# Group-level addressing for the window scatter: four-chunk slices on ScalarE, VectorE and TensorE, with statistics completion counted per group

A Trainium2 kernel in raw Bass, reviewed for correctness before it was run.

## The reference

~~~python
import numpy as np
import jax
import jax.numpy as jnp
def _softmax(x, axis=-1):
    return jax.nn.softmax(x, axis=axis)
def _gelu(x):
    return jax.nn.gelu(x, approximate=True)
def _silu(x):
    return jax.nn.silu(x)
def _sigmoid(x):
    return jax.nn.sigmoid(x)
def _layernorm(x, axis=-1, eps=1e-05):
    m = jnp.mean(x, axis=axis, keepdims=True)
    v = jnp.var(x, axis=axis, keepdims=True)
    return (x - m) / jnp.sqrt(v + eps)
def _scatter_add(tgt, idx, src, axis=0):
    return tgt.at[idx].add(src)
def _segment_sum(src, seg, n):
    return jax.ops.segment_sum(src, seg, n)
kernel_name = 'mk_gnn_ffn_d1_gnn_r8_b1418f'
def setup_inputs(seed: int=0):
    np.random.seed(seed)
    _w = jnp.asarray
    def _rec_inputs():
        import jax
        import jax.numpy as jnp
        _gk = jax.random.key(seed)
        x = -7.329e-05 + 0.9999 * jax.random.normal(jax.random.fold_in(_gk, 1), (1250, 1024), jnp.float32)
        _s = jax.random.randint(jax.random.fold_in(_gk, 2), (10000,), 0, 1250, jnp.int32)
        _d = jax.random.randint(jax.random.fold_in(_gk, 3), (10000,), 0, 1250, jnp.int32)
        _loop = jnp.arange(1250, dtype=jnp.int32)
        src = jnp.concatenate([_s, _d, _loop])
        dst = jnp.concatenate([_d, _s, _loop])
        _o = jnp.argsort(dst, stable=True)
        src = src[_o]
        dst = dst[_o]
        edge_weight = -0.000130211 + 0.031236 * jax.random.normal(jax.random.fold_in(_gk, 12), (21250,), jnp.float32)
        return (x, src, dst, edge_weight)
    x, src, dst, edge_weight = _rec_inputs()
    def _L0_gnn_setup():
        import jax, jax.numpy as jnp
        import numpy as np
        INDIM = 1024
        OUTDIM = 1024
        NNZ = 8192
        N = 6250
        key = jax.random.key(seed)
        k1, k2, k3, k4, k5 = jax.random.split(key, 5)
        x = jax.random.normal(k1, (N, INDIM), dtype=jnp.float32)
        stdv = np.sqrt(6.0 / (INDIM + OUTDIM))
        nnz_weight = jax.random.uniform(k2, (NNZ,), dtype=jnp.float32, minval=-stdv, maxval=stdv)
        bias = jax.random.normal(k3, (OUTDIM,), dtype=jnp.float32) * 0.02
        row = jax.random.randint(k4, (NNZ,), 0, OUTDIM, dtype=jnp.int64)
        col = jax.random.randint(k5, (NNZ,), 0, INDIM, dtype=jnp.int64)
        edge_index = jnp.stack([row, col])
        return {'x': x, 'nnz_weight': nnz_weight, 'bias': bias, 'edge_index': edge_index}
    _L0_gnn_all = _L0_gnn_setup()
    _L0_gnn_in = {k: v for k, v in _L0_gnn_all.items() if k in ('bias',)}
    del _L0_gnn_all
    def _L0_ffn_setup():
        import jax, jax.numpy as jnp
        import numpy as np
        TOP_K = 2
        key = jax.random.key(seed)
        ks = jax.random.split(key, 6)
        B, T, H, E, F = (2, 256, 1024, 8, 512)
        s = 0.02
        return {'hidden_states': jax.random.normal(ks[0], (B, T, H), dtype=jnp.float32), 'router_w': jax.random.normal(ks[1], (E, H), dtype=jnp.float32) * s, 'w1': jax.random.normal(ks[2], (E, F, H), dtype=jnp.float32) * s, 'b1': jax.random.normal(ks[3], (E, F), dtype=jnp.float32) * s, 'w2': jax.random.normal(ks[4], (E, H, F), dtype=jnp.float32) * s, 'b2': jax.random.normal(ks[5], (E, H), dtype=jnp.float32) * s}
    _L0_ffn_all = _L0_ffn_setup()
    _L0_ffn_in = {k: v for k, v in _L0_ffn_all.items() if k in ('router_w', 'w1', 'b1', 'w2', 'b2')}
    del _L0_ffn_all
    return {'x': x, 'src': src, 'dst': dst, 'edge_weight': edge_weight, 'L0_gnn_bias': _L0_gnn_in['bias'], 'L0_ffn_router_w': _L0_ffn_in['router_w'], 'L0_ffn_w1': _L0_ffn_in['w1'], 'L0_ffn_b1': _L0_ffn_in['b1'], 'L0_ffn_w2': _L0_ffn_in['w2'], 'L0_ffn_b2': _L0_ffn_in['b2']}
def reference(x, src, dst, edge_weight, L0_gnn_bias, L0_ffn_router_w, L0_ffn_w1, L0_ffn_b1, L0_ffn_w2, L0_ffn_b2):
    import jax
    import jax.numpy as jnp
    def _L0_gnn_ref(x, nnz_weight, bias, edge_index):
        import jax, jax.numpy as jnp
        import numpy as np
        INDIM = 1024
        OUTDIM = 1024
        NNZ = 8192
        N = 6250
        row, col = (edge_index[0], edge_index[1])
        W = jnp.zeros((OUTDIM, INDIM), dtype=nnz_weight.dtype).at[row, col].add(nnz_weight)
        return x @ W.T + bias
    def _L0_ffn_ref(hidden_states, router_w, w1, b1, w2, b2):
        import jax, jax.numpy as jnp
        import numpy as np
        TOP_K = 2
        x = hidden_states
        router_logits = jnp.einsum('bth,eh->bte', x, router_w)
        topk_values, topk_indices = jax.lax.top_k(router_logits, TOP_K)
        topk_weights = jax.nn.softmax(topk_values.astype(jnp.float32), axis=-1).astype(x.dtype)
        h1 = jnp.einsum('bth,efh->btef', x, w1) + b1
        h1 = jax.nn.gelu(h1, approximate=False)
        expert_outputs = jnp.einsum('btef,ehf->bteh', h1, w2) + b2
        gather_idx = topk_indices[..., None]
        topk_expert_outputs = jnp.take_along_axis(expert_outputs, gather_idx, axis=2)
        mixed_output = jnp.sum(topk_expert_outputs * topk_weights[..., None], axis=2)
        return mixed_output
    edge_index = jnp.stack([src, dst])
    x = x + _L0_gnn_ref(_layernorm(x, axis=-1), edge_weight, L0_gnn_bias, edge_index)
    x = x + _L0_ffn_ref(_layernorm(x, axis=-1)[None], L0_ffn_router_w, L0_ffn_w1, L0_ffn_b1, L0_ffn_w2, L0_ffn_b2)[0]
    return x
_drawn_inputs = setup_inputs
def setup_inputs(seed=0):
    import zlib
    import numpy as np
    out = dict(_drawn_inputs(seed))
    spreads = {}
    factors = {'L0_ffn_b1': 8.0, 'L0_ffn_b2': 3.932}
    for name, (base, spread) in spreads.items():
        noise = np.random.default_rng([zlib.crc32(name.encode()), seed]).standard_normal(out[name].shape)
        drawn = base * np.exp(spread * noise) if base else spread * noise
        out[name] = jnp.asarray(drawn.astype(out[name].dtype))
    for name, factor in factors.items():
        out[name] = (out[name] * factor).astype(out[name].dtype)
    return out
~~~

## The kernel before

This version passed the check below.

Parts that the change does not touch are left out, as marked.

~~~python
from contextlib import ExitStack
import concourse.bass as bass
from concourse import mybir
ALU = mybir.AluOpType
ACT = mybir.ActivationFunctionType
AX = mybir.AxisListType
F32 = mybir.dt.float32
F16 = mybir.dt.float16
I32 = mybir.dt.int32
U32 = mybir.dt.uint32
P = 128
N = 1250
D = 1024
KB = D // P
NE = 21250
E = 8
F = 512
FB = F // P
HALF = 512
EPS = 1e-5
SCALE = 64.0
TILES = (N + P - 1) // P
LAST = N - P
REPEAT = P * TILES - N
WIN = 64
WINS = D // WIN
GRP = 4
CHUNKS = (NE + P - 1) // P
NCH = 172
FAR = 2 ** 20
BIG = 512.0
CAP = N // P * P + 2 * P
DUMP = E * CAP
TILES_MAX = (2 * N + E * (P - 1)) // P
TMAX = 32
UNITS = 8
RING = UNITS // 2
MAGIC = 0x5F3759DF
# ... lines 39 to 41 left out
class Chain:
    def __init__(self, eng, sem, per):
        self.eng, self.sem, self.per, self.base, self.n = eng, sem, per, 0, 0
    def start(self, index):
        assert self.n in (0, self.per), (self.n, self.per)
        self.base, self.n = index * self.per, 0
    def inc(self, ins):
        self.n += 1
        ins.then_inc(self.sem, 1)
    def link(self, ins):
        self.inc(ins)
        self.eng.wait_ge(self.sem, self.base + self.n)
    def link_apart(self, ins, passed):
        self.link(ins)
        self.eng.sem_inc(passed, 1)
def build_program(nc, x, src, dst, edge_w, bias, router, w1u, w2u, b1, b2, c16, c32, ci, cl, out):
    ctx = ExitStack()
    with ctx:
        def sb(name, shape, dt):
            return ctx.enter_context(nc.sbuf_tensor(name, shape, dt))
        def sem(name):
            return ctx.enter_context(nc.semaphore(name))
        lists = nc.dram_tensor("lists", [DUMP + 4 * P, 4], I32).ap()
        rows = nc.dram_tensor("rows", [N, D], I32).ap()
        acc = nc.dram_tensor("acc", [N + P, D], F32).ap()
# ... lines 67 to 70 left out
        wT = slots[:, 1]
        dst1h = slots[:, 0].rearrange("p a b c -> p (a b c)")[:, 0:NCH * WIN].rearrange("p (c n) -> p c n", n=WIN)
        late = sb("late", [P, NCH * 2 * WIN], F16)
        stat = late[:].rearrange("p (c n) -> p c n", n=2 * WIN)
        BCOLS = E * (F + D)
        brow = late[:, 0:BCOLS]
        xs = late[:, BCOLS:BCOLS + 2 * D]
        staging = sb("staging", [P, UNITS, D], F32)
        rows16 = staging[:, RING:UNITS, :].rearrange("p r n -> p (r n)").bitcast(F16).rearrange(
            "p (a h n) -> p a h n", a=2, h=2)
        ring1h = sb("ring1h", [P, 2 * GRP, D], F16)
        x1 = ring1h[:].rearrange("p r n -> p (r n)").bitcast(F32)[:, 0:2 * D].rearrange("p (r n) -> p r n", n=D)
        spare = ring1h[:, GRP:2 * GRP, :].rearrange("p r n -> p (r n)").bitcast(F32)
        quant = spare[:, 0:8 * P].rearrange("p (h q n) -> p h q n", h=2, q=4)
        b12 = spare[0:12, 0:D].bitcast(F16).rearrange("p (a n) -> p a n", a=2)
        tt = spare[0:1, D:D + 2 * TMAX * E].rearrange("p (a i e) -> p a i e", a=2, e=E)
        xin = sb("xin", [P, 2, D], F32)
        xb = sb("xb", [P, 2, D], F32)
        yout = xb[:, 0]
        hgelu = xb[:, 1, 0:F]
        hsplit = xb[:, 1].bitcast(F16)[:, 2 * F:4 * F].rearrange("p (s n) -> p s n", s=2)
        biasb = sb("biasb", [P, D], F32)
        xln = sb("xln", [P, D], F32)
        xln2 = sb("xln2", [P, D], F32)
        wsum = xln2[:]
        row1 = rows16[:, 0]
        row2 = rows16[:, 1]
        xTs = sb("xTs", [P, 3, 2, KB, P], F16)
        xT = xTs[:, 0:2]
        x2T = xTs[:, 2]
        srcw = xTs[:].rearrange("p a b c d -> p (a b c d)").bitcast(F32)[:, 0:WINS * NCH].rearrange(
            "p (w c) -> p w c", w=WINS)
        xsT = x2T
        hT = xTs[:, 0]
        edge_i = xln2[:, 0:4 * P].bitcast(I32).rearrange("p (h j e) -> p h j e", h=2, j=2)
        edge_f = xln2[:, 4 * P:6 * P].rearrange("p (h e) -> p h e", h=2)
        tmp_i = xln2[:, 6 * P:8 * P].bitcast(I32).rearrange("p (h e) -> p h e", h=2)
        behind = slots[:, 0].rearrange("p a b c -> p (a b c)")[:, NCH * WIN:].bitcast(F32)
        eT = behind[:, 0:8 * P].rearrange("p (q n) -> p q n", q=4)
        whl = behind[:, 8 * P:12 * P].rearrange("p (a n) -> p a n", a=2)
        whi16 = sb("whi16", [P, 2 * P], F16)
        bmm = sb("bmm", [P, 2, 2], F32)
        touch = sb("touch", [P, 2, 2, WINS], F32)
        lohi = sb("lohi", [P, 2 * WINS], F32)
        lohiT = sb("lohiT", [2 * WINS, 1], F32)
        wrow = sb("wrow", [1, 6, WINS], F32)
        wtab = sb("wtab", [1, 5, WINS], I32)
        wlow = row2[0:WIN, 1, :].bitcast(F32)
        brow12 = row2[0:12, 0, :].bitcast(F32)
        rw = sb("rw", [P, KB, E], F32)
        rws = sb("rws", [P, KB, 2 * E], F16)
        bn6 = sb("bn6", [P, 2, 2, 6], F32)
        mv = sb("mv", [P, 2, 2], F32)
        nwt = sb("nwt", [P, 5, 2], F32)
        ab0 = sb("ab0", [P, 2, 2], F32)
        ab = sb("ab", [P, 2, 2, 2], F32)
        logit = sb("logit", [P, 2, E], F32)
        m8 = sb("m8", [P, 8], F32)
        i8 = sb("i8", [P, 8], U32)
        idf = sb("idf", [P, 2], F32)
        nb = sb("nb", [P, 1], F32)
        ex = sb("ex", [P, 1], F32)
# ... lines 133 to 148 left out
        psA = ctx.enter_context(nc.psum_tensor("psA", [P, 2, HALF], F32))
        psT = ctx.enter_context(nc.psum_tensor("psT", [P, 2, KB, P], F16))
        psW = ctx.enter_context(nc.psum_tensor("psW", [P, 4, HALF], F32))
# ... lines 152 to 157 left out
        for name in """k32_in consts_in edges_in biases_in brow_in bcast_in pads_set brow_zero quant_done edges_turned
                       parts_done dst1h_done wtab_done range_turned range_done range_row stat_done group_done
                       win_merged dve_passed pool_passed act_passed low_brought wsplit_done xln_done hi1_done lo1_done xb_done t1_done t1_copied
                       gnn_done x1_done stats_done xln2_done hi2_done lo2_done t2_done t2_copied router_done
# ... lines 162 to 167 left out
        S = s
        src1h_ready = [sem(f"src1h_ready{g}") for g in range(GRP)]
        src1h_used = [sem(f"src1h_used{g}") for g in range(GRP)]
        x_in = [sem(f"x_in{h}") for h in range(2)]
        x1_out = [sem(f"x1_out{h}") for h in range(2)]
# ... lines 173 to 178 left out
        ones2 = k16[:, H_ONE2:H_ONE2 + P]
        iota1 = k16[:, H_IOTA:H_IOTA + D]
        scale_col = k32[:, S_SC:S_SC + 1]
        ident32 = k32[:, S_ID:S_ID + P]
# ... lines 183 to 274 left out
        def _(pool):
# ... lines 276 to 298 left out
            low1(1, 1)
            with pool.Fori(0, WINS // 2) as j:
                split_block(j)
            def scatter(t, h):
# ... lines 303 to 305 left out
                for c in range(2):
                    pool.indirect_dma_start(
                        lists, bass.IndirectOffsetOnAxis(ap=slot_i[:, h, c:c + 1], axis=0), ent[:, h, c, :], None
                    ).then_inc(listed[h], 16)
            def gnn_tile(t, h):
# ... lines 311 to 327 left out
            def gather(i):
# ... lines 329 to 335 left out
                pool.sem_inc(S["pool_passed"], 1)
                pool.indirect_dma_start(xs.bitcast(I32), None, rows, bass.IndirectOffsetOnAxis(ap=gidx[:, 0:1], axis=0)
                                        ).then_inc(S["xs_in"], 16)
            for h in range(2):
# ... lines 340 to 347 left out
            def add_rows(i):
# ... lines 349 to 351 left out
                pool.wait_ge(S["dest_done"], i + 1)
                pool.wait_ge(S["y_done"], i + 1)
                pool.sem_inc(S["pool_passed"], 1)
                pool.indirect_dma_start(acc, bass.IndirectOffsetOnAxis(ap=dest_i[:, 0:1], axis=0), yout, None,
                                        compute_op=ALU.add).then_inc(S["y_added"], 16)
            with pool.Fori(0, last) as i:
                gather(i + 3)
                add_rows(i)
            add_rows(last)
        @block.scalar
        def _(act):
            def norm1(t, h, scales):
                if known(t, 1):
                    act.wait_ge(S["lo1_done"], t)
                act.activation(xln[:], xin[:, h, :], ACT.Identity, bias=scales[:, 1:2], scale=scales[:, 0:1]
                               ).then_inc(S["xln_done"], 1)
                act.wait_ge(S["xln_done"], t + 1)
                if known(t, 2):
                    act.wait_ge(S["t1_done"], t - 1)
                act.copy(row1[:, h, 0:D], xln[:]).then_inc(S["hi1_done"], 1)
            for h in range(2):
                act.dma_start(xin[:, h, :], x[h * P:(h + 1) * P, :]).then_inc(x_in[h], 16)
            act.dma_start(biasb[:], bias.to_broadcast([P, D])).then_inc(S["bcast_in"], 16)
            act.wait_ge(S["stats_done"], 1)
            norm1(0, 0, ab0[:, 0])
            norm1(1, 1, ab0[:, 1])
            act.wait_ge(S["parts_done"], 1)
            act.wait_ge(S["dst1h_done"], 1)
            act.wait_ge(S["wtab_done"], 1)
            def stat_group(g):
                for k in range(GRP):
                    c = g * GRP + k
                    one = dst1h[:, bass.ds(c, 1), :].rearrange("p a n -> p (a n)")
                    to = stat[:, bass.ds(c, 1), :].rearrange("p a n -> p (a n)")
                    act.activation(to[:, 0:WIN], one, ACT.Copy, scale=whl[:, 0, bass.ds(c, 1)])
                    ins = act.activation(to[:, WIN:2 * WIN], one, ACT.Copy, scale=whl[:, 1, bass.ds(c, 1)])
                    ins.then_inc(S["stat_done"], 1)
            def stats_for(w):
                begin = act.value_load(wtab[0:1, 3, bass.ds(w, 1)], min_val=0, max_val=NCH // GRP)
                end = act.value_load(wtab[0:1, 4, bass.ds(w, 1)], min_val=0, max_val=NCH // GRP)
                with act.If(end > begin):
                    with act.Fori(begin, end) as g:
                        stat_group(within(g, 0, NCH // GRP - 1))
            def bring_low(w, h):
                groups = act.value_load(wtab[0:1, 1, bass.ds(w, 1)], min_val=2, max_val=NCH // GRP)
                before = act.value_load(wtab[0:1, 2, bass.ds(w, 1)], min_val=0, max_val=WINS * NCH // GRP)
                act.wait_ge(src1h_used[GRP - 1], before + groups + 2)
                if not (isinstance(w, int) and w == 0):
                    act.wait_ge(S["win_merged"], w)
                act.copy(wlow, psW[WIN:2 * WIN, 2 * h:2 * h + 2, :].rearrange("p a n -> p (a n)")
                         ).then_inc(S["low_brought"], 1)
            stats_for(0)
            stats_for(1)
            stats_for(2)
            bring_low(0, 0)
            with act.Fori(1, WINS // 2 - 1) as i:
                stats_for(2 * i + 1)
                bring_low(2 * i - 1, 1)
                stats_for(2 * i + 2)
                bring_low(2 * i, 0)
            stats_for(WINS - 1)
            for w in range(WINS - 3, WINS):
                bring_low(w, w % 2)
            def norm2(t, h, scales):
                if known(t, 1):
                    act.wait_ge(S["lo2_done"], t)
                act.activation(xln2[:], x1[:, h, :], ACT.Identity, bias=scales[:, 1:2], scale=scales[:, 0:1]
                               ).then_inc(S["xln2_done"], 1)
                act.wait_ge(S["xln2_done"], t + 1)
# ... lines 421 to 428 left out
            def gnn_tile(t, h):
# ... lines 430 to 437 left out
                if known(t, 2):
                    act.wait_ge(S["nb_done"], t - 1)
                    if known(t, 3):
                        act.wait_ge(S["gate_done"], t - 2)
                    act.activation(ex[:], m8[:, 1:2], ACT.Exp, bias=nb[:], scale=1.0 / SCALE).then_inc(S["exp_done"], 1)
                if below(t, TILES - 2):
                    norm1(t + 2, h, ab[:, h, :, 0])
            def high_unit(u):
                r = u % RING
                act.wait_ge(unit_in[r], 16 * (u // RING + 1))
                act.activation(slots[:, 0, 0, u, :], staging[:, r, :], ACT.Copy, scale=SCALE).then_inc(S["hi_done"], 1)
            for t in range(TILES + 2):
                gnn_tile(t, t % 2)
# ... lines 451 to 465 left out
            def gelu(i):
                act.wait_ge(S["l1_done"], i + 1)
                act.activation(hgelu, psH, ACT.Gelu, scale=1.0 / SCALE).then_inc(S["gelu_done"], 1)
                act.wait_ge(S["gelu_done"], i + 1)
                act.copy(hsplit[:, 0, :], hgelu).then_inc(S["hhi_done"], 1)
            def gated(i):
                act.wait_ge(S["l2_done"], i + 1)
                if not (isinstance(i, int) and i == 0):
                    act.wait_ge(S["y_added"], 16 * i)
                act.activation(yout, psA[:].rearrange("p a n -> p (a n)"), ACT.Copy,
                               scale=ents[:, bass.ds(i & 7, 1), 2:3].rearrange("p a n -> p (a n)").bitcast(F32)
                               ).then_inc(S["y_done"], 1)
            def next_weights(i, units):
                fresh = act.value_load(ftab[0:1, 2, bass.ds(i, 1)], min_val=0, max_val=1)
                e = act.value_load(ftab[0:1, 0, bass.ds(i, 1)], min_val=0, max_val=E - 1)
                with act.If(fresh * (E - 1 - e) > 0):
                    for u in units:
                        act.wait_ge(unit_in[u], 16 * e + (48 if u < RING else 16))
                        to = slots[:, bass.ds((e + 1) & 1, 1), 0, u, :].rearrange("p a n -> p (a n)")
                        act.activation(to, staging[:, u, :], ACT.Copy, scale=SCALE).then_inc(S["hi_done"], 1)
            gelu(0)
            with act.Fori(0, last) as i:
# ... lines 488 to 496 left out
        def _(dve):
# ... lines 498 to 503 left out
            def bn(src_tile, kind):
                for b in range(2):
                    c_ln.inc(dve.bn_stats(bn6[:, kind, b, :], src_tile[:, b * HALF:(b + 1) * HALF]))
            def scales(first, kinds, scale, bias):
                k = slice(first, first + kinds)
                dve.wait_ge(S["c_ln"], c_ln.base + c_ln.n)
# ... lines 510 to 513 left out
                m, y, z, q = (nwt[:, j, k] for j in range(4))
                c_ln.link(dve.tensor_scalar(m, mv[:, k, 1], EPS, None, ALU.add))
                c_ln.link(dve.tensor_scalar(y.bitcast(I32), m.bitcast(I32), -0.5, float(MAGIC), ALU.mult, ALU.add))
                c_ln.link(dve.tensor_tensor(z, m, y, ALU.mult))
                for three in (3.0, 12.0, 768.0):
# ... lines 519 to 521 left out
                    c_ln.link(dve.scalar_tensor_tensor(y, q, -three, y, ALU.add, ALU.mult))
                dve.tensor_scalar(scale, y, -1.0 / 8192, None, ALU.mult)
                dve.scalar_tensor_tensor(bias, mv[:, k, 0], 1.0 / 8192, y, ALU.mult, ALU.mult
                                         ).then_inc(S["stats_done"], 1)
# ... lines 526 to 532 left out
            L = c_edge.link
            dve.wait_ge(S["edges_in"], 16 * 9)
            dve.wait_ge(S["k32_in"], 16)
            c_edge.start(0)
            L(dve.tensor_scalar(tmp_i, edge_i[:, :, 1, :], 6, None, ALU.arith_shift_right))
            L(dve.tensor_copy(quant[:, :, 0, :], tmp_i))
            L(dve.tensor_scalar(tmp_i, edge_i[:, :, 1, :], WIN - 1, None, ALU.bitwise_and))
            c_edge.inc(dve.tensor_copy(quant[:, :, 1, :], tmp_i))
            c_edge.inc(dve.tensor_scalar(quant[:, :, 2, :], edge_i[:, :, 0, :], 1.0, None, ALU.add))
            L(dve.tensor_scalar(quant[:, :, 3, :], edge_f, SCALE, None, ALU.mult))
            dve.engine_nop().then_inc(S["quant_done"], 1)
            R = c_rng.link
            c_rng.start(0)
            c_rng.inc(dve.tensor_reduce(bmm[:, 0, :], quant[:, :, 0, :], AX.X, ALU.min))
            R(dve.tensor_reduce(bmm[:, 1, :], quant[:, :, 0, :], AX.X, ALU.max))
            wi = k32[:, S_I16:S_I16 + WINS]
            for h in range(2):
                R(dve.tensor_scalar(touch[:, h, 0, :], wi, bmm[:, 0, h:h + 1], None, ALU.is_ge))
                R(dve.scalar_tensor_tensor(touch[:, h, 1, :], wi, bmm[:, 1, h:h + 1], touch[:, h, 0, :], ALU.is_le, ALU.mult))
                R(dve.tensor_scalar(touch[:, h, 0, :], touch[:, h, 1, :], k32[:, S_CH + h:S_CH + h + 1], -BIG,
                                    ALU.mult, ALU.add))
                R(dve.tensor_scalar(touch[:, h, 1, :], touch[:, h, 1, :], k32[:, S_CH + 2 + h:S_CH + 3 + h], None, ALU.mult))
            R(dve.tensor_tensor(lohi[:].rearrange("p (a w) -> p a w", a=2), touch[:, 0], touch[:, 1], ALU.max))
            dve.engine_nop().then_inc(S["range_done"], 1)
            dve.wait_ge(S["edges_turned"], 1)
            L(dve.tensor_copy(eT, psA[:].rearrange("p a n -> p (a n)").rearrange("p (q n) -> p q n", q=4)))
            L(dve.tensor_copy(whi16[:], eT[:, 3, :]))
            L(dve.tensor_copy(whl[:, 0, :], whi16[:]))
            L(dve.tensor_tensor(whl[:, 1, :], eT[:, 3, :], whl[:, 0, :], ALU.subtract))
            dve.engine_nop().then_inc(S["parts_done"], 1)
            shape = [P, NCH, WIN]
            dve.tensor_tensor(dst1h, eT[:, 1, 0:NCH].unsqueeze(2).to_broadcast(shape),
                              k32[:, S_I64:S_I64 + WIN].unsqueeze(1).to_broadcast(shape), ALU.is_equal
                              ).then_inc(S["dst1h_done"], 1)
            filled = [0]
            def R(ins):
                c_rng.inc(ins)
                w = filled[0]
                if w < WINS:
                    c_edge.inc(dve.scalar_tensor_tensor(srcw[:, w, :], eT[:, 0, 0:NCH], float(w), eT[:, 2, 0:NCH],
                                                        ALU.is_equal, ALU.mult))
                    filled[0] += 1
                dve.wait_ge(S["c_rng"], c_rng.base + c_rng.n)
            dve.wait_ge(S["range_turned"], 1)
            R(dve.tensor_reduce(lohiT[:], psT[0:2 * WINS, 0].rearrange("p a n -> p (a n)").bitcast(F32)[:, 0:P], AX.X, ALU.max))
            dve.engine_nop().then_inc(S["range_row"], 1)
            dve.wait_ge(S["range_turned"], 2)
            R(dve.tensor_copy(wrow[:, 0:2, :].rearrange("p a w -> p (a w)"),
                              psT[0:1, 1].rearrange("p a n -> p (a n)").bitcast(F32)[:, 0:2 * WINS]))
            R(dve.scalar_tensor_tensor(wrow[:, 2, :], wrow[:, 0, :], -1.0, wrow[:, 1, :], ALU.mult, ALU.min))
            R(dve.tensor_scalar(wrow[:, 2, :], wrow[:, 2, :], float(NCH - 2 * GRP), None, ALU.min))
            R(dve.tensor_tensor(wrow[:, 3, :], wrow[:, 1, :], wrow[:, 2, :], ALU.subtract))
            R(dve.tensor_scalar(wrow[:, 3, :], wrow[:, 3, :], float(GRP - 1), None, ALU.add))
            R(dve.tensor_copy(wtab[:, 0:2, :], wrow[:, 2:4, :]))
            R(dve.tensor_scalar(wtab[:, 1, :], wtab[:, 1, :], 2, None, ALU.arith_shift_right))
            R(dve.tensor_scalar(wtab[:, 1, :], wtab[:, 1, :], 2.0, None, ALU.max))
            R(dve.tensor_copy(wrow[:, 3, :], wtab[:, 1, :]))
            R(dve.memset(wrow[:, 5, :], 1.0))
            R(dve.tensor_tensor_scan(wrow[:, 4, :], wrow[:, 5, :], wrow[:, 3, :], 0.0, ALU.mult, ALU.add))
            R(dve.tensor_tensor(wtab[:, 2, :], wrow[:, 4, :], wrow[:, 3, :], ALU.subtract))
            R(dve.scalar_tensor_tensor(wtab[:, 4, :], wtab[:, 1, :], float(GRP), wtab[:, 0, :], ALU.mult, ALU.add))
            R(dve.tensor_scalar(wtab[:, 4, :], wtab[:, 4, :], float(GRP - 1), None, ALU.add))
            R(dve.tensor_scalar(wtab[:, 4, :], wtab[:, 4, :], 2, None, ALU.arith_shift_right))
            R(dve.tensor_copy(wrow[:, 3, :], wtab[:, 4, :]))
            R(dve.tensor_tensor_scan(wrow[:, 4, :], wrow[:, 5, :], wrow[:, 3, :], 0.0, ALU.mult, ALU.max))
            R(dve.memset(wtab[:, 3, 0:1], 0))
            R(dve.tensor_copy(wtab[:, 4, :], wrow[:, 4, :]))
            R(dve.tensor_copy(wtab[:, 3, 1:WINS], wrow[:, 4, 0:WINS - 1]))
            dve.engine_nop().then_inc(S["wtab_done"], 1)
            assert filled[0] == WINS
            dve.wait_ge(S["c_edge"], c_edge.base + c_edge.n)
            dve.wait_ge(S["consts_in"], 32)
            def onehots(g, w, c):
                for k in range(GRP):
                    dve.wait_ge(src1h_used[k], g + 1)
                    dve.tensor_scalar(ring1h[:, bass.ds(GRP * (g & 1) + k, 1), :].rearrange("p a n -> p (a n)"), iota1, srcw[:, bass.ds(w, 1), bass.ds(c + k, 1)].rearrange(
                        "p a n -> p (a n)"), None, ALU.is_equal).then_inc(src1h_ready[k], 1)
            def window(w):
                first = dve.value_load(wtab[0:1, 0, bass.ds(w, 1)], min_val=0, max_val=NCH - 2 * GRP)
                groups = dve.value_load(wtab[0:1, 1, bass.ds(w, 1)], min_val=2, max_val=NCH // GRP)
                before = dve.value_load(wtab[0:1, 2, bass.ds(w, 1)], min_val=0, max_val=WINS * NCH // GRP)
                with dve.Fori(0, groups) as j:
                    onehots(before + j, w, within(first + GRP * j, 0, NCH - GRP))
            def merge(w, h):
                dve.wait_ge(S["low_brought"], w + 1)
                if h == 0 and not (isinstance(w, int) and w == 0):
                    dve.wait_ge(S["wsplit_done"], w // 2)
                dve.tensor_tensor(wsum[WIN * h:WIN * h + WIN, :],
                                  psW[0:WIN, 2 * h:2 * h + 2, :].rearrange("p a n -> p (a n)"), wlow, ALU.add
                                  ).then_inc(S["win_merged"], 1)
            window(0)
            window(1)
            merge(0, 0)
            with dve.Fori(1, WINS // 2) as i:
                window(2 * i)
                merge(2 * i - 1, 1)
                window(2 * i + 1)
                merge(2 * i, 0)
            merge(WINS - 1, 1)
            dve.wait_ge(S["biases_in"], 48)
            c_tab.start(0)
            T_ = c_tab.link
            T_(dve.tensor_scalar(rws[:, :, 0:E], rw[:], SCALE, None, ALU.mult))
            T_(dve.scalar_tensor_tensor(rws[:, :, E:2 * E], rw[:], SCALE, rws[:, :, 0:E], ALU.mult, ALU.subtract))
            T_(dve.tensor_scalar(b12[:, 0, :], brow12[:], SCALE, None, ALU.mult))
            T_(dve.scalar_tensor_tensor(b12[:, 1, :], brow12[:], SCALE, b12[:, 0, :], ALU.mult, ALU.subtract))
            dve.engine_nop().then_inc(S["rws_done"], 1)
# ... lines 640 to 661 left out
            def route(t, h):
                dve.wait_ge(S["router_done"], t + 1)
                c_rt.start(t)
                K = c_rt.link
# ... lines 666 to 668 left out
                K(dve.max_index(i8[:], m8[:], logit[:, 1, :]))
                dve.tensor_scalar(nb[:], m8[:, 0:1], -1.0 / SCALE, None, ALU.mult).then_inc(S["nb_done"], 1)
                K(dve.tensor_copy(idf[:], i8[:, 0:2]))
                c_rt.inc(dve.tensor_scalar(pick[:, 0, :], k32[:, S_I8:S_I8 + E], idf[:, 0:1], mask_col(t), ALU.is_equal, ALU.mult))
                K(dve.tensor_scalar(pick[:, 1, :], k32[:, S_I8:S_I8 + E], idf[:, 1:2], mask_col(t), ALU.is_equal, ALU.mult))
                if known(t, 1):
                    dve.wait_ge(S["rank_done"], t)
# ... lines 676 to 686 left out
            def low_unit(t):
# ... lines 688 to 690 left out
                lo = slots[:, 0, 1, bass.ds(u, 1), :].rearrange("p a n -> p (a n)")
                st = staging[:, bass.ds(u % RING, 1), :].rearrange("p a n -> p (a n)")
                dve.scalar_tensor_tensor(lo, st, SCALE, hi, ALU.mult, ALU.subtract).then_inc(S["lo_done"], 1)
            def residual(t, h):
                dve.wait_ge(S["gnn_done"], t + 1)
# ... lines 696 to 701 left out
            def gnn_tile(t, h):
# ... lines 703 to 713 left out
                if known(t, 2):
                    dve.wait_ge(S["xln_done"], t if below(t, TILES) and not isinstance(t, int) else min(t, TILES))
                    dve.wait_ge(S["xln2_done"], t - 2 if below(t, TILES + 2) and not isinstance(t, int) else t - 2)
                if one or two:
                    first = 0 if one else 1
                    kinds = 2 if one and two else 1
                    scales(first, kinds, ab[:, h, 0, first:first + kinds], ab[:, h, 1, first:first + kinds])
                if known(t, 2) and below(t, TILES):
# ... lines 722 to 732 left out
            T_(dve.tensor_copy(cnts[:, 0, :], psR[0:1, 0:E]))
            T_(dve.tensor_scalar(cnts[:, 1, :], cnts[:, 0, :], float(P - 1), None, ALU.add))
            T_(dve.tensor_copy(cnti[:, 0, :], cnts[:, 1, :]))
            T_(dve.tensor_scalar(cnti[:, 0, :], cnti[:, 0, :], 7, None, ALU.arith_shift_right))
            T_(dve.tensor_scalar(cnts[:, 2, :], cnti[:, 0, :], 1.0, None, ALU.max))
            T_(dve.memset(cnts[:, 3, :], 1.0))
            T_(dve.tensor_tensor_scan(cnts[:, 4, :], cnts[:, 3, :], cnts[:, 2, :], 0.0, ALU.mult, ALU.add))
            T_(dve.tensor_copy(fmisc[:, 1, :], cnts[:, 4, :]))
            T_(dve.tensor_scalar(fmisc[:, 2, :], cnts[:, 4, :], -1.0, None, ALU.add))
            T_(dve.tensor_tensor(fmisc[:, 0, :], cnts[:, 0, :], k32[0:1, S_EB:S_EB + E], ALU.add))
            ti = k32[0:1, S_IT:S_IT + TMAX]
# ... lines 744 to 747 left out
            T_(dve.tensor_reduce(tf[:, 1, :], tt[:, 1], AX.X, ALU.add))
            T_(dve.tensor_scalar(tf[:, 2, :], tf[:, 0, :], float(E - 1), None, ALU.min))
            T_(dve.tensor_copy(ftab[:, 0, :], tf[:, 2, :]))
            T_(dve.tensor_tensor(tf[:, 3, :], ti, tf[:, 1, :], ALU.subtract))
            T_(dve.tensor_scalar(ftab[:, 2, :], tf[:, 3, :], 0.0, None, ALU.is_equal))
            T_(dve.tensor_scalar(tf[:, 4, :], tf[:, 3, :], float(P), None, ALU.mult))
            T_(dve.scalar_tensor_tensor(ftab[:, 1, :], tf[:, 2, :], float(CAP), tf[:, 4, :], ALU.mult, ALU.add))
            dve.engine_nop().then_inc(S["table_done"], 1)
# ... lines 756 to 772 left out
                with dve.If(fresh * (E - 1 - e) > 0):
                    for u in units:
                        dve.wait_ge(S["hi_done"], UNITS * (e + 1) + u + 1)
                        base = slots[:, bass.ds((e + 1) & 1, 1), :, u, :].rearrange("p a s n -> p (a s) n")
                        dve.scalar_tensor_tensor(base[:, 1, :], staging[:, u, :], SCALE, base[:, 0, :],
                                                 ALU.mult, ALU.subtract).then_inc(S["lo_done"], 1)
            with dve.Fori(0, last) as i:
                next_weights(i, range(RING))
                split_h(i + 1)
                copy_rows(i + 2)
                next_weights(i, range(RING, UNITS))
                copy_h(i + 1)
        @block.tensor
        def _(pe):
            pe.wait_ge(S["quant_done"], 1)
            turned = psA[:].rearrange("p a n -> p (a n)").rearrange("p (q h n) -> p q h n", q=4, h=2)
            for q in range(4):
                for h in range(2):
                    ins = pe.transpose(turned[:, q, h, :], quant[:, h, q, :], ident32)
            ins.then_inc(S["edges_turned"], 1)
            pe.wait_ge(S["range_done"], 1)
            pe.transpose(psT[0:2 * WINS, 0].rearrange("p a n -> p (a n)").bitcast(F32)[:, 0:P], lohi[:], ident32
                         ).then_inc(S["range_turned"], 1)
            pe.wait_ge(S["range_row"], 1)
            pe.transpose(psT[0:1, 1].rearrange("p a n -> p (a n)").bitcast(F32)[:, 0:2 * WINS], lohiT[:],
                         ident32[0:2 * WINS, 0:2 * WINS]).then_inc(S["range_turned"], 1)
            for k in range(GRP):
                pe.sem_inc(src1h_used[k], 2)
            pe.wait_ge(S["wtab_done"], 1)
            def group(g, c, h, start):
                for k in range(GRP):
                    pe.wait_ge(S["stat_done"], c + k + 1)
                    pe.wait_ge(src1h_ready[k], g + 1)
                    st = stat[:, bass.ds(c + k, 1), :].rearrange("p a n -> p (a n)")
                    hot = ring1h[:, bass.ds(GRP * (g & 1) + k, 1), :].rearrange("p a n -> p (a n)")
                    for b in range(2):
                        ins = pe.matmul(psW[:, 2 * h + b, :], st, hot[:, b * HALF:(b + 1) * HALF],
                                        start=(start and k == 0), stop=False, skip_group_check=True)
                    ins.then_inc(src1h_used[k], 1)
            def window(w, h):
                first = pe.value_load(wtab[0:1, 0, bass.ds(w, 1)], min_val=0, max_val=NCH - 2 * GRP)
                groups = pe.value_load(wtab[0:1, 1, bass.ds(w, 1)], min_val=2, max_val=NCH // GRP)
                before = pe.value_load(wtab[0:1, 2, bass.ds(w, 1)], min_val=0, max_val=WINS * NCH // GRP)
                if not isinstance(w, int):
                    pe.wait_ge(S["win_merged"], w - 1)
                group(before, first, h, True)
                with pe.Fori(1, groups) as j:
                    group(before + j, within(first + GRP * j, 0, NCH - GRP), h, False)
            window(0, 0)
            window(1, 1)
            with pe.Fori(1, WINS // 2) as i:
                window(2 * i, 0)
                window(2 * i + 1, 1)
            def turn(rows, out_t, done):
                for part in range(2):
                    for k in range(KB):
                        ins = pe.transpose(out_t[:, part, k, :], rows[:, part * D + k * P:part * D + (k + 1) * P], ident)
                ins.then_inc(done, 1)
            def turn1(t, h):
                pe.wait_ge(S["lo1_done"], t + 1)
                if known(t, 1):
                    pe.wait_ge(S["t1_copied"], t)
                if known(t, 3):
                    pe.wait_ge(S["t2_copied"], t - 2)
                turn(row1[:, h, :], psT, S["t1_done"])
# ... lines 838 to 849 left out
            def router_mm(t):
# ... lines 851 to 853 left out
                for part in range(2):
                    for k in range(KB):
                        ins = pe.matmul(psR[:, 0:2 * E], x2T[:, part, k, :], rws[:, k, :],
                                        start=(part == 0 and k == 0), stop=(part == 1 and k == KB - 1))
                ins.then_inc(S["router_done"], 1)
            def products(t, h, blocks):
                for k in blocks:
                    for part, wpart in ((0, 0), (0, 1), (1, 0)):
                        for b in range(2):
                            ins = pe.matmul(psG[h][:, b * HALF:(b + 1) * HALF], xT[:, h, part, k, :],
                                            wT[:, wpart, k, b * HALF:(b + 1) * HALF],
                                            start=(k == 0 and part == 0 and wpart == 0), stop=(k == KB - 1 and part == 1))
                if blocks[-1] == KB - 1:
                    ins.then_inc(S["gnn_done"], 1)
            def gnn_tile(t, h):
                now = below(t, TILES)
# ... lines 870 to 886 left out
                if now:
                    products(t, h, (6, 7))
            pe.wait_ge(S["wsplit_done"], WINS // 2)
            pe.wait_ge(S["rws_done"], 1)
            turn1(0, 0)
# ... lines 892 to 902 left out
            def layer1(i, e):
# ... lines 904 to 909 left out
                for k in range(KB):
                    cols = slice((k % 2) * F, (k % 2) * F + F)
                    for part, wpart in ((0, 0), (0, 1), (1, 0)):
                        ins = pe.matmul(psH, xsT[:, part, k, :], slot[:, wpart, k // 2, cols],
                                        start=False, stop=(k == KB - 1 and part == 1))
                ins.then_inc(S["l1_done"], 1)
            def turn_h(i):
                pe.wait_ge(S["hlo_done"], i + 1)
                if not (isinstance(i, int) and i == 0):
                    pe.wait_ge(S["ht_copied"], i)
                for part in range(2):
                    for f in range(FB):
                        ins = pe.transpose(psHT[:, part, f, :], hsplit[:, part, f * P:(f + 1) * P], ident)
                ins.then_inc(S["ht_done"], 1)
            def layer2(i, e):
                pe.wait_ge(S["ht_copied"], i + 1)
# ... lines 926 to 931 left out
                for f in range(FB):
                    for part, wpart in ((0, 0), (0, 1), (1, 0)):
                        for b in range(2):
                            ins = pe.matmul(psA[:, b, :], hT[:, part, f, :], slot[:, wpart, 4 + f, b * HALF:(b + 1) * HALF],
                                            start=False, stop=(f == FB - 1 and part == 1))
                ins.then_inc(S["l2_done"], 1)
            turn_rows(0)
            layer1(0, 0)
# ... lines 940 to 980 left out
def kernel(x, src, dst, edge_weight, L0_gnn_bias, L0_ffn_router_w, L0_ffn_w1, L0_ffn_b1, L0_ffn_w2, L0_ffn_b2):
# ... lines 982 to 998 left out
    args = {name: nc.dram_tensor(name, a.shape, mybir.dt.from_np(a.dtype), kind="ExternalInput").ap()
            for name, a in arrays.items()}
    out = nc.dram_tensor("out", (N, D), F32, kind="ExternalOutput").ap()
# ... lines 1002 to 1005 left out
~~~

## The change

The sparse weight matrix is built window by window from one-hot blocks, and each engine handled four chunks with a separate run-time offset for every chunk. This version forms one four-chunk slice per operand and group, then picks the chunk with a constant index, so that fewer run-time offsets are needed. The source values are addressed through a flat view, which turns the pair of window and chunk into one offset. ScalarE now reports a whole group of statistics with one increment of `GRP`, and TensorE waits once per group.

~~~diff
--- before.py
+++ after.py
@@ -97,10 +97,10 @@
         row2 = rows16[:, 1]
         xTs = sb("xTs", [P, 3, 2, KB, P], F16)
         xT = xTs[:, 0:2]
         x2T = xTs[:, 2]
-        srcw = xTs[:].rearrange("p a b c d -> p (a b c d)").bitcast(F32)[:, 0:WINS * NCH].rearrange(
-            "p (w c) -> p w c", w=WINS)
+        srcw_flat = xTs[:].rearrange("p a b c d -> p (a b c d)").bitcast(F32)[:, 0:WINS * NCH]
+        srcw = srcw_flat.rearrange("p (w c) -> p w c", w=WINS)
         xsT = x2T
         hT = xTs[:, 0]
         edge_i = xln2[:, 0:4 * P].bitcast(I32).rearrange("p (h j e) -> p h j e", h=2, j=2)
         edge_f = xln2[:, 4 * P:6 * P].rearrange("p (h e) -> p h e", h=2)
@@ -378,15 +378,14 @@
             act.wait_ge(S["parts_done"], 1)
             act.wait_ge(S["dst1h_done"], 1)
             act.wait_ge(S["wtab_done"], 1)
             def stat_group(g):
+                one4, to4 = dst1h[:, bass.ds(GRP * g, GRP), :], stat[:, bass.ds(GRP * g, GRP), :]
+                w4 = whl[:, :, bass.ds(GRP * g, GRP)]
                 for k in range(GRP):
-                    c = g * GRP + k
-                    one = dst1h[:, bass.ds(c, 1), :].rearrange("p a n -> p (a n)")
-                    to = stat[:, bass.ds(c, 1), :].rearrange("p a n -> p (a n)")
-                    act.activation(to[:, 0:WIN], one, ACT.Copy, scale=whl[:, 0, bass.ds(c, 1)])
-                    ins = act.activation(to[:, WIN:2 * WIN], one, ACT.Copy, scale=whl[:, 1, bass.ds(c, 1)])
-                    ins.then_inc(S["stat_done"], 1)
+                    act.activation(to4[:, k, 0:WIN], one4[:, k, :], ACT.Copy, scale=w4[:, 0, k:k + 1])
+                    ins = act.activation(to4[:, k, WIN:2 * WIN], one4[:, k, :], ACT.Copy, scale=w4[:, 1, k:k + 1])
+                ins.then_inc(S["stat_done"], GRP)
             def stats_for(w):
                 begin = act.value_load(wtab[0:1, 3, bass.ds(w, 1)], min_val=0, max_val=NCH // GRP)
                 end = act.value_load(wtab[0:1, 4, bass.ds(w, 1)], min_val=0, max_val=NCH // GRP)
                 with act.If(end > begin):
@@ -602,12 +601,14 @@
             assert filled[0] == WINS
             dve.wait_ge(S["c_edge"], c_edge.base + c_edge.n)
             dve.wait_ge(S["consts_in"], 32)
             def onehots(g, w, c):
+                hot4 = ring1h[:, bass.ds(GRP * (g & 1), GRP), :]
+                src4 = srcw_flat[:, bass.ds(w * NCH + c, GRP)]
                 for k in range(GRP):
                     dve.wait_ge(src1h_used[k], g + 1)
-                    dve.tensor_scalar(ring1h[:, bass.ds(GRP * (g & 1) + k, 1), :].rearrange("p a n -> p (a n)"), iota1, srcw[:, bass.ds(w, 1), bass.ds(c + k, 1)].rearrange(
-                        "p a n -> p (a n)"), None, ALU.is_equal).then_inc(src1h_ready[k], 1)
+                    dve.tensor_scalar(hot4[:, k, :], iota1, src4[:, k:k + 1], None, ALU.is_equal
+                                      ).then_inc(src1h_ready[k], 1)
             def window(w):
                 first = dve.value_load(wtab[0:1, 0, bass.ds(w, 1)], min_val=0, max_val=NCH - 2 * GRP)
                 groups = dve.value_load(wtab[0:1, 1, bass.ds(w, 1)], min_val=2, max_val=NCH // GRP)
                 before = dve.value_load(wtab[0:1, 2, bass.ds(w, 1)], min_val=0, max_val=WINS * NCH // GRP)
@@ -799,13 +800,14 @@
             for k in range(GRP):
                 pe.sem_inc(src1h_used[k], 2)
             pe.wait_ge(S["wtab_done"], 1)
             def group(g, c, h, start):
+                st4 = stat[:, bass.ds(c, GRP), :]
+                hot4 = ring1h[:, bass.ds(GRP * (g & 1), GRP), :]
+                pe.wait_ge(S["stat_done"], c + GRP)
                 for k in range(GRP):
-                    pe.wait_ge(S["stat_done"], c + k + 1)
                     pe.wait_ge(src1h_ready[k], g + 1)
-                    st = stat[:, bass.ds(c + k, 1), :].rearrange("p a n -> p (a n)")
-                    hot = ring1h[:, bass.ds(GRP * (g & 1) + k, 1), :].rearrange("p a n -> p (a n)")
+                    st, hot = st4[:, k, :], hot4[:, k, :]
                     for b in range(2):
                         ins = pe.matmul(psW[:, 2 * h + b, :], st, hot[:, b * HALF:(b + 1) * HALF],
                                         start=(start and k == 0), stop=False, skip_group_check=True)
                     ins.then_inc(src1h_used[k], 1)
~~~

## The check

The check is the build for the chip, then a run in the instruction-level simulator with its race detector on. The run must end, and the outputs must be finite and agree with the reference within bounds. The ways it can end:

A. it passes
B. a data race: two accesses to the same memory (SBUF, PSUM or DRAM) that nothing orders, a PSUM bank conflict among them
C. a semaphore race: a wait that different increments can meet, or an increment or clear that is not ordered with a wait and can change what the wait sees
D. deadlock or hang: instructions wait on each other for ever, whether the build finds the cycle, the simulator stops, or the run times out
E. NaN or inf turns up in an output or on the way
F. wrong values: finite, but they differ from the reference by more than the check allows
G. a read of memory that was never written or still holds another tile's data, or an access out of bounds
H. the build refuses the kernel: no space, an operand or instruction that the hardware rules do not allow, or a check of the builder such as low-precision accumulation
I. the chip stops the program with an error

## The review, before the run

**`stat`: ScalarE writes, TensorE reads.** ScalarE used to add 1 to `stat_done` after each chunk. It now adds 4 after the eighth activation, with `ins.then_inc(S["stat_done"], GRP)`. The total is still four per group.

Groups on ScalarE are aligned to four chunks, while TensorE's `c` starts at `wtab[0]`, which need not be aligned. Take c = 5: TensorE reads chunks 5..8 and waits for 9. The counter passes 4, 8, 12, so the wait opens at 12, when group 2 (chunks 8..11) is done. In general, reaching c+4 means that the group holding chunk c+3 has finished.

Seven activations carry no increment. The old code already left the first half of each chunk without one, relying on ScalarE's in-order completion. The Trainium skill's PSUM page calls that queue strict FIFO. One engine alone raises this counter, so no other increment can meet the wait.

**Reachability of the wait.** `wtab[4]` is ceil((first + 4·groups)/4), then a running maximum. `wtab[3]` is that value for the window before. After `stats_for(w)` the counter is therefore at least first + 4·groups, the largest value window w asks for. The old wait for k = 3 asked for the same c+4.

At the upper end, 21250 edges give 167 chunks, so first + 4·groups stays at or below 172, with `first` capped at 164. The counter can reach 172.

**Deadlock.** ScalarE runs `stats_for` for windows 0, 1 and 2 before `bring_low(0, 0)`, and in the loop always issues window w's statistics before waiting for that window's matmuls. The wait moved in front of chunk 0 needs nothing from TensorE's current group. VectorE does not depend on it.

**`ring1h`.** The offset `GRP * (g & 1)` plus a constant k is the slot used before. `src1h_used[k]` starts at 2. VectorE waits for g+1 and TensorE increments per k, so a slot is rewritten only after group g−2 has been consumed. `src1h_ready[k]` still rises once per chunk. This is safe.

**`srcw_flat`.** The view `(w c)` has row length NCH = 172, so element (w, c+k) lies at w·172 + c + k. WINS is 16. The last slice is 15·172 + 168 = 2748 up to 2752, exactly the view's width. `xTs` holds 6144 fp16 = 3072 fp32 values per partition, so the view fits. The write side uses the same storage through `srcw[:, w, :]`, and the wait on `c_edge` before the first window remains.

**Other shapes.** `dst1h` and `stat` slices end at 4·42 + 4 = 172. `whl` has 256 columns. `w4[:, 0, k:k+1]` and `src4[:, k:k+1]` are still [P, 1], and the activation operands are still [P, 64]. Constant indexing of a run-time slice is already used, for example `base[:, 1, :]` in `next_weights`.

**PSUM.** The `psW` banks, the `start=(start and k == 0)` flag and the `win_merged` and `low_brought` waits are untouched.

**Numerics.** The same instructions run on the same values in the same order. No new memory is read.

**Least trusted place.** `then_inc(S["stat_done"], GRP)` is the only compute increment above 1 attached to an instruction in the code shown. The Trainium skill's overview lists compute semaphores as incremented by 1. If the builder enforces that, it would refuse the kernel. The code already uses `pe.sem_inc(src1h_used[k], 2)`, a separate instruction, so adding more than one is possible in principle, and `then_inc` takes a general amount. A smaller doubt is `w * NCH + c` with w a Python integer, which needs integer-plus-expression support.

Chances: A 79%, B 3%, C 3%, D 2%, E 1%, F 1%, G 2%, H 8%, I 1%.

Forecast: A

## The result

The version passed the check.

## Which parts matter

Each of these was run through the same check:

- the change without its part at lines 382 to 388 (from `for k in range(GRP):`) of the kernel before: passed the check
- the change without its part at lines 606 to 609 (from `for k in range(GRP):`) of the kernel before: passed the check
- the change without its part at lines 803 to 807 (from `for k in range(GRP):`) of the kernel before: passed the check

## Why

The build accepted the kernel and the simulator run met its bounds. Each of three further runs, with one rewritten part put back, also passed. The new and the old form of each part therefore work beside the new form of the other two.

**Statistics count.** ScalarE writes `stat` and TensorE reads it; `stat_done` orders the two.
- Per group the counter still gains 4, now through `ins.then_inc(S["stat_done"], GRP)` after the eighth activation.
- TensorE's `pe.wait_ge(S["stat_done"], c + GRP)` need not hit a multiple of 4. For c = 5 it asks for 9 and opens at 12, when chunks 8 to 11 are finished too.
- For any c, a multiple of 4 that is at least c + 4 covers chunk c + 3.

Both mixed runs of this pair passed: single increments with the group wait, and the group increment with the old waits for `c + k + 1`. The two forms ask for the same value at k = 3.

**Reachability.** ScalarE produces whole groups up to `wtab[4]`. That entry is formed as first + 4·groups, plus `float(GRP - 1)`, shifted right by 2, which rounds up. The last group of a window waits for first + 4·groups, and the rounded end is never below it.

**Order of the waits.** The wait now stands before chunk 0, so chunks 0 to 2 may be released later than before.
- VectorE depends on this indirectly, because `onehots` waits for `src1h_used[k]`, which TensorE raises after its matmuls.
- The chain does not close. In ScalarE's order, `stats_for(2 * i + 1)` stands after the previous trip's `bring_low`, for window 2i−2.
- That call needs TensorE's matmuls of window 2i−2 and the merges through window 2i−3, which VectorE places after `window` 2i−2. The statistics of window 2i−2 come still earlier on ScalarE.
- `stats_for(2 * i + 2)` follows `bring_low(2 * i - 1, 1)` and is closed in the same way, one window later.

**One-hot ring.** `GRP * (g & 1)` plus a constant k names the same slot as before. `src1h_ready[k]` and `src1h_used[k]` still count once per chunk, with the head start `pe.sem_inc(src1h_used[k], 2)`. A slot is rewritten only after group g−2 has been consumed.

**Flat source view.** `w * NCH + c` with NCH = 172 equals the old pair of indices. The last legal slice is 2748 to 2752, the width of `srcw_flat`. The writes through `srcw` and the reads through the flat view share storage, and the wait on `c_edge` before the first window is unchanged.

**Slips that would have broken it (not run).**
- Had the moved increment stayed at 1, the counter would end at 43 at most, and a wait for any larger `c + GRP` would never open.
- Had it sat on an earlier chunk's activation, TensorE could read `stat` chunks that nothing orders.
- Had the end been rounded down, a window whose end is not aligned could wait for a group that ScalarE produces only later or never.
- A row length other than 172 in the flat offset would, from window 1 on, compare against the wrong chunk's or window's sources.

**Not settled.** The constants that set `first` and the highest chunk are partly in left-out lines. One set of edges does not show every alignment of `first`. No run shown measures whether fewer offsets make the kernel faster.

## On a chip

No run on a chip is shown. The Trainium skill's page "Trainium Kernel Development and Optimization" lists compute semaphores as incremented by 1, so the attached increment of 4 has only the build and the simulator behind it. Seven of a group's eight activations now rely on the eighth's increment to show that their writes have landed; the skill's PSUM page calls the ScalarE queue strict FIFO without saying when each write lands, and the old code relied on the same order for half of its activations.

## The review in hindsight

The forecast was right. The deciding step was "reaching c+4 means that the group holding chunk c+3 has finished", together with the check that `wtab[4]` rounds up, so that every wait can be met. The mixed runs bear out the pairing of increment and wait.

The main doubt was that the builder might refuse `then_inc(S["stat_done"], GRP)`. It accepted it, and nothing in the code shown could have settled that before the build.

One step was loose: "VectorE does not depend on it." VectorE does depend on the moved wait, through `dve.wait_ge(src1h_used[k], g + 1)` and TensorE's increments. The conclusion holds, but showing it takes following ScalarE's `bring_low`, VectorE's `merge` and their `window` order round the loop, which the review did in part.

## What to carry to other kernels

When per-item increments are merged into one per group, check at least these things: the total per group, that the increment sits on the group's last instruction and that the engine finishes its instructions in order, and that the producer's end is rounded up to cover the largest wait. For a consumer that starts off the group boundary, check that its greater-or-equal wait cannot open before the group holding its last item is finished; the passing runs with either side put back are consistent with this, though they do not show which alignments occurred. When a wait moves earlier in a loop, follow the indirect dependences through every engine before calling it free of deadlock.
